# A change to a kernel

A Trainium2 kernel in raw Bass. Each change is traced through the code before it is run; then its result is given, and at the end why.

## The inputs

From the reference program:

~~~python
kernel_name = 'mk_gps_d1_gnn_r8_a27c6f'
~~~

The reference program's inputs, by name, type and shape:

~~~text
x: float32 [12500, 256]
src: int32 [212500]
dst: int32 [212500]
edge_weight: float32 [212500]
L0_gnn_W1: float32 [256, 256]
L0_gnn_b1: float32 [256]
L0_gnn_W2: float32 [256, 256]
L0_gnn_b2: float32 [256]
L0_mix_Wq: float32 [256, 256]
L0_mix_Wk: float32 [256, 256]
L0_mix_Wv: float32 [256, 256]
L0_mix_Wm: float32 [256, 256]
L0_mix_W1: float32 [512, 512]
L0_mix_W2: float32 [512, 256]
L0_mix_g1: float32 [256]
L0_mix_b1: float32 [256]
L0_mix_g2: float32 [256]
L0_mix_b2: float32 [256]
L0_ffn_gate_w: float32 [256, 8]
L0_ffn_gate_b: float32 [8]
L0_ffn_w1: float32 [8, 256, 1024]
L0_ffn_b1: float32 [8, 1024]
L0_ffn_w2: float32 [8, 1024, 256]
L0_ffn_b2: float32 [8, 256]
~~~

## The kernel

This version passes the check below. Parts that the changes do not touch are left out, as marked.

~~~python
import concourse.bass as bass
from concourse import mybir
from contextlib import ExitStack
import numpy as np
F32 = mybir.dt.float32
I32 = mybir.dt.int32
U8 = mybir.dt.uint8
ALU = mybir.AluOpType
ACT = mybir.ActivationFunctionType
AX = mybir.AxisListType
P = 128
N = 12500
# ... lines 13 to 15 left out
GROUP = 4
TURN = 4
SUB = 2
BANKS = TURN // SUB
SLOTS = GROUP * TURN
TURNS = -(-E // (P * SLOTS))
NCH = TURNS * SLOTS
NT = TURNS
NP = NT * P
WIN = 64
# ... lines 26 to 32 left out
KVS = P + 1
F1 = 512
NE = 8
F = 1024
FC = F // P
CAP = -(-5 * N // (4 * NE))
ROWS = -(-CAP // P) * P
TB = 256
TRASH = NE * ROWS
XW = D + 2
ZERO = -(-(TRASH // P) // TURNS)
PB = 2
PSLOTS = 4
ST = 2
SETS = 7
PAIR = 2
LAG = 8
UNITS = 2 * -(-N // (2 * P))
# ... lines 51 to 56 stand in the diff
assert 1 << LOG_WIN == WIN and 1 << LOG_TB == TB and NP >= N and TURNS % 2 == 0 and NT % (PB * PSLOTS) == 0
assert UNITS % (SETS * ST) == 0 and UNITS % 2 == 0 and LAG % 2 == 0 and UNITS > TURNS - LAG
def wait_apart(engine, semaphore, value, passed):
    engine.wait_ge(semaphore, value)
    engine.sem_inc(passed, 1)
def semaphores(nc, ctx, suffix=""):
    taken = []
    def sem(name):
        taken.append(nc.alloc_semaphore(name=f"{name}{suffix}"))
        return taken[-1]
    def clear():
        nc.clear_and_free_semaphores(taken)
        nc.all_engine_barrier()
    ctx.callback(clear)
    return sem
class Memory:
# ... lines 73 to 78 stand in the diff
            body(i, u)
    with engine.Fori(peeled, loops) as i:
        for u in range(2):
            body(i, u)
def before_first(i, u, n):
    return isinstance(i, int) and 2 * i + u < n
def prepare(nc, m):
    with ExitStack() as ctx:
        def sb(name, shape, dt):
            return ctx.enter_context(nc.sbuf_tensor(name, shape, dt))
        sem = semaphores(nc, ctx)
        rows = sb("ln_rows", [P, PSLOTS, PB, D], F32)
# ... lines 91 to 95 left out
        dst_rows = sb("dst_rows", [TURNS, TURN, GROUP * P], I32)
        low = sb("low", [TURNS, TURN], I32)
        high = sb("high", [TURNS, TURN], I32)
        span = sb("span", [TURNS, TURN], I32)
        more = sb("more", [TURNS, 2], I32)
        least = sb("least", [TURNS, 1], I32)
        taken = sb("taken", [TURNS, 1], I32)
        dst_i = sb("dst_i", [P, NCH], I32)
        dst_f = sb("dst_f", [P, NCH], F32)
        low_all = sb("low_all", [P, TURNS * TURN], I32)
        low_f = sb("low_f", [P, TURNS * TURN], F32)
        more_row = sb("more_row", [1, TURNS, 2], I32)
        early = sb("early", [1, 1], I32)
# ... lines 109 to 111 left out
        iota_i = sb("iota_i", [P, WIN], I32)
        node_i = sb("node_i", [P, NT], I32)
# ... lines 114 to 133 left out
        xn_blocks = m.xn[0:NP, :].rearrange("(b p j) f -> b p j f", p=P, j=PB)
        n_blocks = NT // PB
        loops = n_blocks // PSLOTS
        consts = [
# ... lines 138 to 147 left out
            (m.wgt[:, 0:NCH], m.in_wgt),
        ]
        with nc.Block("prepare") as block:
            @block.sync
            def _(sp):
                sp.dma_start(dst_rows[:, :, :],
                             m.in_dst_rows.rearrange("t (g e) -> t g e", g=TURN)).then_inc(edges_loaded, 16)
                sp.dma_start(dst_i[:, :], m.in_dst).then_inc(edges_loaded, 16)
                for s in range(PSLOTS):
                    sp.dma_start(rows[:, s, :, :], x_blocks[s]).then_inc(x_loaded[s], 16)
                with sp.Fori(1, loops) as i:
                    for s in range(PSLOTS):
                        sp.wait_ge(xn_done, i * PSLOTS + (s + 1 - PSLOTS))
                        sp.dma_start(rows[:, s, :, :],
                                     x_blocks[bass.ds(i * PSLOTS + s, 1)].rearrange("b p j f -> (b p) j f")
                                     ).then_inc(x_loaded[s], 16)
                for to, of in consts:
                    sp.dma_start(to, of).then_inc(consts_loaded, 16)
                sp.wait_ge(consts_loaded, 16 * len(consts))
            @block.scalar
            def _(act):
                def store(i, s):
                    act.wait_ge(xn_done, i * PSLOTS + s + 1)
                    act.dma_start(xn_blocks[bass.ds(i * PSLOTS + s, 1)].rearrange("b p j f -> (b p) j f"),
                                  normed[:, s, :, :]).then_inc(xn_stored[s], 16)
                act.wait_ge(eps_set, 1)
                with act.Fori(0, loops) as i:
                    for s in range(PSLOTS):
# ... lines 176 to 178 left out
                        if s:
                            store(i, s - 1)
                    store(i, PSLOTS - 1)
                act.wait_ge(zero_set, 1)
                act.dma_start(m.xn[NP:NP + P, :], m.zeros[:, 0:D]).then_inc(pad_stored, 16)
                act.wait_ge(pad_stored, 16)
                for s in range(PSLOTS):
                    act.wait_ge(xn_stored[s], 16 * loops)
            @block.gpsimd
            def _(pool):
# ... lines 189 to 202 left out
                pool.dma_start(low_all[:, :],
                             m.low_dram.rearrange("(o t) g -> o (t g)", o=1).to_broadcast([P, TURNS * TURN])
                             ).then_inc(spans_back, 16)
                pool.dma_start(m.table[0:1, :, 0:TURN],
# ... lines 207 to 210 left out
            def _(dve):
# ... lines 212 to 228 left out
                def statistics(i, s):
                    dve.wait_ge(x_loaded[s], 16 * i + 16)
                    for j in range(PB):
                        last = nc.vector.bn_stats(stats[:, s, j, :], rows[:, s, j, :])
# ... lines 233 to 237 left out
                def normalise(i, s, first):
# ... lines 239 to 243 left out
                    for j in range(PB):
                        last = nc.vector.tensor_scalar(normed[:, s, j, :], rows[:, s, j, :], mv[:, s, j, 0:1],
# ... lines 246 to 256 left out
                with dve.Fori(2, loops) as i:
                    turn(i, False)
                normalise(loops - 1, PSLOTS - 1, False)
                dve.wait_ge(iotas_done, 4)
                nc.vector.tensor_copy(m.cols[:, :], iota_i[:, :]).then_inc(tables_done, 1)
                nc.vector.tensor_scalar(m.valid[:, :], node_i[:, :], float(N), None, ALU.is_lt).then_inc(tables_done, 1)
# ... lines 263 to 272 left out
                nc.vector.tensor_tensor(m.dst_rel[:, 0:NCH].rearrange("p (g c) -> p g c", c=GROUP),
                                        dst_f[:, :].rearrange("p (g c) -> p g c", c=GROUP),
                                        low_f[:, :].rearrange("p (g o) -> p g o", o=1)
                                        .to_broadcast([P, TURNS * TURN, GROUP]), ALU.subtract).then_inc(tables_done, 1)
                nc.vector.tensor_tensor_scan(more_sum[:, :], more_one[:, :], more_f[:, :], 0.0,
                                             ALU.mult, ALU.add).then_inc(tables_done, 1)
                dve.wait_ge(tables_done, 8)
                nc.vector.tensor_copy(m.table[0:1, :, TURN + 1], more_sum[:, :]).then_inc(tables_done, 1)
                nc.vector.tensor_tensor(m.table[0:1, :, TURN], more_sum[:, :], more_f[:, :],
                                        ALU.subtract).then_inc(tables_done, 1)
                nc.vector.memset(m.dst_rel[:, NCH:NCH + SLOTS], 0.0).then_inc(tables_done, 1)
                nc.vector.memset(m.wgt[:, NCH:NCH + SLOTS], 0.0).then_inc(tables_done, 1)
                dve.wait_ge(consts_loaded, 16 * len(consts))
                nc.vector.tensor_scalar(m.ln1_gh[:, :], m.ln1_gh[:, :], -0.5, None, ALU.mult).then_inc(tables_done, 1)
                nc.vector.tensor_scalar(m.ln2_gh[:, :], m.ln2_gh[:, :], -0.5, None, ALU.mult).then_inc(tables_done, 1)
# ... lines 288 to 294 stand in the diff
        sem = semaphores(nc, ctx, layer)
        def ps(name, a, b):
            bank = ctx.enter_context(nc.psum_tensor(f"{name}{layer}", [P, BANK], F32))
            return bank[:, 0:a * b].rearrange("p (a b) -> p a b", a=a)
        def shared(name, one, two):
            bank = ctx.enter_context(nc.psum_tensor(f"{name}{layer}", [P, BANK], F32))
            first = one[0] * one[1]
            return [of.rearrange("p (a b) -> p a b", a=a) for of, a in
                    ((bank[:, 0:first], one[0]), (bank[:, first:first + two[0] * two[1]], two[0]))]
        rows = sb("rows", [P, 2, SLOTS, D])
        sel = sb("sel", [P, 2, SLOTS, WIN])
        idx = sb("idx", [P, 2, SLOTS], I32)
# ... lines 307 to 313 stand in the diff
        sel_ready = sem("sel_ready")
        summed = sem("summed")
        added = sem("added")
        turn_added = sem("turn_added")
        agg_zeroed = sem("agg_zeroed")
        further_sel = sem("further_sel")
        further_sum = sem("further_sum")
        further_step = sem("further_step")
        further_steps = 1 + TURN
        mix = mixer(nc, m, sb, sem, ps, shared)
        dense = denser(nc, m, sb, sem, ps, shared)
        loops = TURNS // 2
        def window_products(g, u, before):
            for h in range(KD):
                for c in range(GROUP):
                    k = g * GROUP + c
                    last = nc.tensor.matmul(sums[:, g, h, :], rows[:, u, k, h * P:(h + 1) * P], sel[:, u, k, :],
                                            start=(c == 0), stop=(c == GROUP - 1))
                    if h == 0 and c == 0 and before is not None:
                        last.then_inc(before, 1)
            return last
        def selection(u):
            for k in range(SLOTS):
                last = nc.vector.tensor_scalar(sel[:, u, k, :], m.cols[:, :], rel_now[:, u, k:k + 1],
                                               wgt_now[:, u, k:k + 1], ALU.is_equal, ALU.mult)
            return last
        def add_window(g, at):
            window = m.agg[:, :, bass.ds(at, WIN)]
            return nc.vector.tensor_tensor(window, window, sums[:, g, :, :], ALU.add)
        with nc.Block(f"gather{layer}") as block:
            @block.sync
            def _(sp):
# ... lines 346 to 370 stand in the diff
            @block.gpsimd
            def _(pool):
                with pool.Fori(0, loops) as i:
# ... lines 374 to 380 stand in the diff
                            ).then_inc(rows_loaded[u][k // (GROUP * SUB)], 16)
            @block.vector
            def _(dve):
                def take(t, u):
                    nc.vector.tensor_copy(rel_now[:, u, :], m.dst_rel[:, bass.ds(t * SLOTS, SLOTS)]
                                          ).then_inc(rel_ready, 1)
                    nc.vector.tensor_copy(wgt_now[:, u, :], m.wgt[:, bass.ds(t * SLOTS, SLOTS)]
                                          ).then_inc(rel_ready, 1)
                    dve.wait_ge(rel_ready, 2 * t + 2)
                    selection(u).then_inc(sel_ready, 1)
                nc.vector.memset(m.agg[:, :, :], 0.0).then_inc(agg_zeroed, 1)
                mix.dve_begin(dve)
                dense.dve_begin(dve)
                take(0, 0)
                dve.wait_ge(agg_zeroed, 1)
                def turn(i, u):
                    t = 2 * i + u
                    dense.dve(dve, i, u, 0)
                    mix.dve(dve, i, u, 0)
                    if not before_first(i, u, 1):
                        dve.wait_ge(summed, t)
                        dve.sem_inc(m.passed, 1)
                    take(t + 1, 1 - u)
                    mix.dve(dve, i, u, 1)
                    dense.dve(dve, i, u, 1)
# ... lines 406 to 417 stand in the diff
                            nc.vector.tensor_scalar(rel_now[:, u, :], rel_now[:, u, :], float(-WIN), None,
                                                    ALU.add).then_inc(further_step, 1)
                            dve.wait_ge(further_step, further_steps * w + 1)
                            selection(u).then_inc(further_sel, 1)
                            dve.wait_ge(further_sum, w + 1)
                            for g in range(TURN):
                                at = low[g] + (w - first + 1) * WIN
                                inside = at <= SPARE
                                at = dve.snap(inside * at + (1 - inside) * SPARE).with_bounds(min_val=0, max_val=SPARE)
                                add_window(g, at).then_inc(further_step, 1)
                                wait_apart(dve, further_step, further_steps * w + g + 2, m.passed)
                    dve.sem_inc(turn_added, 1)
                    mix.dve(dve, i, u, 3)
                two_by_two(dve, loops, turn, dense.peeled)
# ... lines 432 to 434 left out
            def _(act):
# ... lines 436 to 443 left out
                two_by_two(act, loops, turn, dense.peeled)
                mix.act_end(act)
                dense.act_end(act, turn_added)
            @block.tensor
            def _(pe):
                pe.sem_inc(rows_used[0], 1)
                mix.pe_begin(pe)
                dense.pe_begin(pe)
                def turn(i, u):
                    t = 2 * i + u
                    first, end = load_values(nc, mybir.EngineType.PE, m.table[0:1, bass.ds(t, 1), TURN:TURN + 2], NP)
                    mix.pe(pe, i, u, 0)
                    if not before_first(i, u, 1):
                        wait_apart(pe, turn_added, t, m.pe_passed)
# ... lines 458 to 464 stand in the diff
                        if g == TURN - 2:
                            dense.pe(pe, i, u)
                    last.then_inc(summed, 1)
                    with pe.If(first < end):
                        with pe.Fori(first, end) as w:
                            pe.wait_ge(further_sel, w + 1)
                            for g in range(TURN):
                                last = window_products(g, u, None)
                            last.then_inc(further_sum, 1)
                    mix.pe(pe, i, u, TURN)
                two_by_two(pe, loops, turn, dense.peeled)
# ... lines 476 to 478 left out
def dense_first(nc, m, sb, sem, ps, shared):
# ... lines 480 to 497 left out
    def copy_nodes(act, j, u, n):
        nc.scalar.copy(nodes[:, :, :], m.agg[:, :, bass.ds(n * P, P)]).then_inc(nodes_ready, 1)
# ... lines 500 to 520 left out
    def store(sp, j, u, n):
        sp.wait_ge(h_ready, 2 * j + (u + 1))
        sp.dma_start(m.h1[bass.ds(n * P, P), :], h[:, u, :]).then_inc(h_stored[u], 16)
    def due(i, u):
        return not before_first(i, u, LAG)
    def left(engine):
        return [engine.value_load(m.again[0:1, k:k + 1], min_val=0, max_val=half) for k in range(2)]
    behind = LAG // 2
    def load_weights(sp):
        sp.dma_start(w_g1[:, :, :], m.in_w_g1.rearrange("(k p) n -> p k n", p=P)).then_inc(weights_loaded, 16)
        sp.dma_start(b_g1[:, :], m.in_b_g1.rearrange("(o n) -> o n", o=1).to_broadcast([P, D])
                     ).then_inc(weights_loaded, 16)
    def sp(sp, i, u):
        if due(i, u):
            store(sp, i - behind, u, 2 * (i - behind) + u)
    def sp_end(sp):
        for n in range(TURNS - LAG, UNITS):
            store(sp, n // 2, n % 2, n)
        for u in range(2):
            sp.wait_ge(h_stored[u], 16 * half)
        first, end = left(sp)
        with sp.If(first < end):
            with sp.Fori(first, end) as r:
                for u in range(2):
                    store(sp, half + r, u, 2 * r + u)
            for u in range(2):
                sp.wait_ge(h_stored[u], 16 * UNITS)
    def pe_begin(pe):
        pe.wait_ge(weights_loaded, 32)
        pe.sem_inc(m.pe_passed, 1)
    def pe(pe, i, u):
        if due(i, u):
            product(pe, i - behind, u)
# ... lines 554 to 556 left out
        first, end = left(pe)
# ... lines 558 to 564 left out
    def dve(dve, i, u, place):
        j = i - behind
        if place == 0 and not before_first(i, u, LAG + 1):
            past = (j, 0) if u else (j - 1, 1)
            elu(dve, *past, before_first(i, u, LAG + 3))
# ... lines 570 to 576 left out
        first, end = left(dve)
# ... lines 578 to 582 left out
    def act(act, i, u, place, turn_added):
        if due(i, u):
            if place == 0:
                act.wait_ge(turn_added, 2 * i + u)
                copy_nodes(act, i - behind, u, 2 * (i - behind) + u)
            if place == 2:
                exponential(act, i - behind, u)
# ... lines 590 to 594 left out
        first, end = left(act)
# ... lines 596 to 601 left out
    dense.load_weights, dense.sp, dense.sp_end = load_weights, sp, sp_end
# ... lines 603 to 606 left out
def keys_values(nc, m, sb, sem, ps, shared):
    mix = Memory()
# ... lines 609 to 615 left out
    values = sb("values", [P, KD, KVS])
# ... lines 617 to 632 left out
    def load(sp, t, u):
        sp.dma_start(tile[:, u, :], m.xn[bass.ds(t * P, P), :]).then_inc(tile_loaded[u], 16)
    def load_weights(sp):
        for to, of in ((w_k, m.in_w_k), (w_v, m.in_w_v)):
            sp.dma_start(to[:, :, :], of.rearrange("(k p) n -> p k n", p=P)).then_inc(weights_loaded, 16)
    def free(sp, i, u):
# ... lines 639 to 643 left out
    def pe(pe, i, u, place):
# ... lines 645 to 656 left out
        if place == 3:
            pe.wait_ge(keys_ready, t + 1)
            pe.wait_ge(values_ready, 2 * t + 2)
            for h in range(KD):
                nc.tensor.matmul(total[:, h, :], keys[:, h * P:(h + 1) * P], values[:, h, :], start=False, stop=False)
# ... lines 662 to 673 left out
    def act(act, i, u, place):
# ... lines 675 to 677 left out
        act.dma_start(m.xe[bass.ds(t * (ZERO * P), ZERO * P), :].rearrange("(p n) f -> p n f", p=P),
# ... lines 679 to 683 left out
        nc.scalar.copy(values[:, :, 0:P], proj[1][:, 0, :].rearrange("p (k n) -> p k n", k=KD)).then_inc(values_ready, 1)
        nc.scalar.copy(values[:, :, P:KVS],
                       m.valid[:, bass.ds(t, 1)].rearrange("p (o n) -> p o n", o=1).to_broadcast([P, KD, 1])
# ... lines 687 to 689 left out
    def after():
        with nc.Block("kv") as block:
            @block.vector
            def _(dve):
                dve.wait_ge(total_done, 1)
                nc.vector.memset(m.kv[:, :, :], 0.0).then_inc(kv_zeroed, 1)
                dve.wait_ge(kv_zeroed, 1)
                for j in range(HC):
                    head = slice(j * HD, (j + 1) * HD)
                    nc.vector.tensor_scalar(m.kv[head, :, head], total[head, :, head], 1.0 / N, None, ALU.mult)
                    nc.vector.tensor_copy(m.kv[head, :, P + j:P + j + 1], total[head, :, P:KVS]).then_inc(kv_done, 1)
# ... lines 701 to 707 stand in the diff
def attend(nc, m, sb, sem, ps, shared):
    mix = Memory()
    tile = sb("tile", [P, 2, D])
    xt = sb("xt", [P, 2, KD, P])
    q_min = sb("q_min", [P, KD, P])
    queries = q_min
    den = sb("den", [P, KD, HC])
    inv = sb("inv", [P, KD, HC])
    msg = sb("msg", [P, D])
    msg_t = sb("msg_t", [P, KD, P])
    norm_t = msg_t
# ... lines 719 to 754 left out
    base_ready = sem("base_ready")
    scaled_ready = sem("scaled_ready")
    mixed = sem("mixed")
    stored = [sem(f"mix_stored{u}_") for u in range(2)]
    result_free = [sem(f"result_free{u}_") for u in range(2)]
    ln_step = [sem(f"ln_step{n}_") for n in range(2)]
    var_ready = [sem(f"var_ready{n}_") for n in range(2)]
    log_ready = [sem(f"log_ready{n}_") for n in range(2)]
    guess_ready = [sem(f"guess_ready{n}_") for n in range(2)]
    inv_sd_ready = [sem(f"inv_sd_ready{n}_") for n in range(2)]
    def load(sp, t, u):
# ... lines 766 to 783 stand in the diff
            last = nc.tensor.transpose(tile_ps[:, h, :], tile[:, u, h * P:(h + 1) * P], m.ident[:, :])
        last.then_inc(tile_turned, 1)
    def project_queries(pe, t, u):
        pe.wait_ge(xt_ready, t + 1)
        for h in range(KD):
            for k in range(KD):
                last = nc.tensor.matmul(query_ps[:, h, :], m.w_q[:, k, h * P:(h + 1) * P], xt[:, u, k, :],
                                        start=(k == 0), stop=(k == KD - 1))
        last.then_inc(query_projected, 1)
    def mlp_output(pe, t):
        pe.wait_ge(hidden_ready, t + 1)
        for o in range(F1 // P):
# ... lines 796 to 801 left out
    def pe(pe, i, u, place):
        t = 2 * i + u
        if place == 1:
# ... lines 805 to 808 left out
            if not before_first(i, u, 1):
# ... lines 810 to 820 left out
        if place == 4:
# ... lines 822 to 827 left out
            for o in range(F1 // P):
                for k in range(2 * KD):
                    of = xt[:, u, k, :] if k < KD else norm_t[:, k - KD, :]
                    last = nc.tensor.matmul(hidden_ps[:, o, :], m.w_1[:, k, o * P:(o + 1) * P], of,
# ... lines 832 to 871 left out
    def dve(dve, i, u, place):
# ... lines 873 to 877 left out
        if place == 1:
            dve.wait_ge(num_ready, t + 1)
            nc.vector.tensor_scalar(den[:, :, :], num_ps[:, :, P:KVW], ATT_EPS, 1.0 / N,
# ... lines 881 to 888 left out
            if not before_first(i, u, 1):
                output_variance(dve, t - 1)
        if place == 2:
            if not before_first(i, u, 1):
# ... lines 893 to 917 left out
    def act(act, i, u, place):
        t = 2 * i + u
        if place == 0:
            if not before_first(i, u, 1):
                guess_sd(act, t - 1, 1)
            act.wait_ge(msg_turned, t + 1)
            nc.scalar.copy(msg_t[:, :, :], turn_ps[:, :, :]).then_inc(msg_t_ready, 1)
            copy_tile(act, t + 1, 1 - u)
        if place == 1:
            guess_sd(act, t, 0)
        if place == 2:
            act.wait_ge(norm_turned, t + 1)
            for h in range(KD):
                nc.scalar.activation(norm_t[:, h, :], turn_ps[:, h, :], ACT.Identity, scale=m.ln1_gh[:, h:h + 1],
                                     bias=m.ln1_b[:, h:h + 1]).then_inc(norm_t_ready, 1)
            exp_query(act, t + 1)
            act.wait_ge(hidden_done, t + 1)
# ... lines 935 to 941 stand in the diff
    mix.load_weights = lambda sp: None
    mix.after = lambda: None
    return mix
def dense_second(nc, m, sb, sem, ps, shared):
    dense = Memory()
    w_g2 = sb("w_g", [P, KD, D])
    b_g2 = sb("b_g", [P, D])
    nodes = sb("agg_nodes", [P, KD, P])
    x_in = sb("x_in", [P, 2, D])
    mix_in = sb("mix_in", [P, 2, D])
    pre = sb("pre", [P, D])
# ... lines 953 to 985 left out
    behind = LAG // 2
# ... lines 987 to 991 left out
    def copy_nodes(act, j, u, n):
        nc.scalar.copy(nodes[:, :, :], m.agg[:, :, bass.ds(n * P, P)]).then_inc(nodes_ready, 1)
# ... lines 994 to 1007 left out
    def gate_products(pe, j, u, first):
        c = count(j, u)
        if not first:
            wait_apart(pe, logits_ready, c, m.pe_passed)
# ... lines 1012 to 1063 left out
    def take_logits(dve, j, u, n):
        dve.wait_ge(logits_done, count(j, u) + 1)
        nc.vector.tensor_tensor(m.logits[:, bass.ds(n, 1), :], logit_ps[:, :, :],
                                m.gate_b[:, :].rearrange("p (o e) -> p o e", o=1), ALU.add).then_inc(logits_ready, 1)
    def load(sp, j, u, n, fresh):
        if not fresh:
            sp.wait_ge(x2_ready, count(j, u) - 1)
        sp.dma_start(x_in[:, u, :], m.x[bass.ds(n * P, P), :]).then_inc(x_loaded[u], 16)
        sp.dma_start(mix_in[:, u, :], m.mix[bass.ds(n * P, P), :]).then_inc(mix_loaded[u], 16)
    def store(sp, j, u, n):
        sp.wait_ge(x2_ready, count(j, u) + 1)
        sp.dma_start(m.x2[bass.ds(n * P, P), :], x2[:, u, :]).then_inc(x2_stored[u], 16)
        sp.dma_start(m.out[bass.ds(n * P, P), :], x2[:, u, :]).then_inc(x2_stored[u], 16)
        sp.wait_ge(xf_ready, count(j, u) + 1)
        sp.dma_start(m.xf[bass.ds(n * P, P), :], xf[:, u, :]).then_inc(xf_stored[u], 16)
    def since(i, u, turns):
        return not before_first(i, u, turns)
    def left(engine):
        return [engine.value_load(m.again[0:1, k:k + 1], min_val=0, max_val=half) for k in range(2)]
    def load_weights(sp):
        sp.dma_start(w_g2[:, :, :], m.in_w_g2.rearrange("(k p) n -> p k n", p=P)).then_inc(weights_loaded, 16)
        sp.dma_start(b_g2[:, :], m.in_b_g2.rearrange("(o n) -> o n", o=1).to_broadcast([P, D])
                     ).then_inc(weights_loaded, 16)
    def exchange(sp, j, u, started):
        if started:
            before = pair(j, u, 1)
            store(sp, *before, count(*before))
        after = pair(j + 1, u, 1)
        load(sp, *after, count(*after), not started or (isinstance(j, int) and count(*after) < 2))
    def sp(sp, i, u):
        if since(i, u, LAG - 1):
            exchange(sp, i - behind, u, since(i, u, LAG + 1))
    def sp_end(sp):
        for c in range(TURNS - LAG, UNITS):
            if c < UNITS - 1:
                exchange(sp, c // 2, c % 2, True)
            else:
                store(sp, (c - 1) // 2, (c - 1) % 2, c - 1)
        store(sp, half - 1, 1, UNITS - 1)
# ... lines 1103 to 1105 left out
        first, end = left(sp)
        with sp.If(first < end):
            with sp.Fori(first, end) as r:
                for u in range(2):
                    load(sp, half + r, u, 2 * r + u, False)
                    store(sp, half + r, u, 2 * r + u)
# ... lines 1112 to 1114 left out
    def pe_begin(pe):
        pe.wait_ge(weights_loaded, 32)
        pe.sem_inc(m.pe_passed, 1)
    def pe_step(pe, j, u, c):
        if c is None or 3 <= c < UNITS + 3:
            gate_products(pe, *pair(j, u, 3), c == 3)
        if c is None or 2 <= c < UNITS + 2:
            if c is None or c >= 3:
                wait_apart(pe, pre_ready, count(j, u) if c is None or c < UNITS else UNITS, m.pe_passed)
            turn_rows(pe, *pair(j, u, 2))
        elif c == 1:
            wait_apart(pe, pre_ready, 1, m.pe_passed)
# ... lines 1127 to 1130 left out
    def pe(pe, i, u):
        if since(i, u, LAG):
            pe_step(pe, i - behind, u, number(i, u))
# ... lines 1134 to 1136 left out
        first, end = left(pe)
# ... lines 1138 to 1158 left out
    def dve(dve, i, u, place):
        if since(i, u, LAG):
            dve_step(dve, i - behind, u, number(i, u), place)
# ... lines 1162 to 1165 left out
        first, end = left(dve)
# ... lines 1167 to 1183 left out
    def act(act, i, u, place, turn_added):
        if since(i, u, LAG):
            if place == 0:
                act.wait_ge(turn_added, 2 * i + u)
            act_step(act, i - behind, u, number(i, u), place)
# ... lines 1189 to 1193 left out
        first, end = left(act)
# ... lines 1195 to 1202 left out
    dense.load_weights, dense.sp, dense.sp_end = load_weights, sp, sp_end
# ... lines 1204 to 1207 left out
def route(nc, m):
    with ExitStack() as ctx:
        def sb(name, shape, dt=F32):
            return ctx.enter_context(nc.sbuf_tensor(name, shape, dt))
        sem = semaphores(nc, ctx)
# ... lines 1213 to 1217 left out
        most = sb("most", [P, NT])
# ... lines 1219 to 1221 left out
        first = sb("first", [P, NT])
# ... lines 1223 to 1230 left out
        left_i = sb("left_i", [P, NE], I32)
        left_f = sb("left_f", [P, NE])
        spare_i = sb("spare_i", [P, NT], I32)
        spare_f = sb("spare_f", [P, NT])
        blocks_i = sb("blocks_i", [1, NE], I32)
# ... lines 1236 to 1245 left out
        def by_tile(of):
            return of.rearrange("p (j o) -> p j o", o=1).to_broadcast([P, NT, NE])
        def by_expert(of):
            return of.rearrange("p (o e) -> p o e", o=1).to_broadcast([P, NT, NE])
        with nc.Block("route") as block:
# ... lines 1251 to 1266 left out
            def _(dve):
# ... lines 1268 to 1272 left out
                link(nc.vector.tensor_reduce(most[:, :], m.logits[:, :, :], AX.X, ALU.max))
                nc.vector.tensor_tensor(m.logits[:, :, :], m.logits[:, :, :], by_tile(most[:, :]),
# ... lines 1275 to 1324 left out
def scatter(nc, m):
    with ExitStack() as ctx:
        def sb(name, shape, dt=F32):
            return ctx.enter_context(nc.sbuf_tensor(name, shape, dt))
        sem = semaphores(nc, ctx)
        rows = sb("s_rows", [P, SETS, ST, XW])
        row_now = sb("row_now", [P, SETS, ST], I32)
        rows_loaded = [sem(f"s_rows_loaded{u}") for u in range(SETS)]
        row_ready = [sem(f"s_row_ready{u}") for u in range(SETS)]
        scattered = [sem(f"scattered{u}") for u in range(SETS)]
        loops = UNITS // (SETS * ST)
        xf_blocks = m.xf.rearrange("(b j p) f -> b p j f", p=P, j=ST)
        with nc.Block("scatter") as block:
            @block.sync
            def _(sp):
                for u in range(SETS):
                    sp.dma_start(rows[:, u, :, 0:D], xf_blocks[u]).then_inc(rows_loaded[u], 16)
                with sp.Fori(1, loops) as i:
                    for u in range(SETS):
                        sp.wait_ge(scattered[u], 16 * ST * i)
                        sp.dma_start(rows[:, u, :, 0:D],
                                     xf_blocks[bass.ds(SETS * i + u, 1)].rearrange("b p j f -> (b p) j f")
                                     ).then_inc(rows_loaded[u], 16)
            @block.vector
            def _(dve):
                def take(b, u):
                    nc.vector.tensor_copy(rows[:, u, :, D], m.token[:, bass.ds(b * ST, ST)])
                    nc.vector.tensor_copy(rows[:, u, :, D + 1], m.prob[:, bass.ds(b * ST, ST)])
                    nc.vector.tensor_copy(row_now[:, u, :], m.row[:, bass.ds(b * ST, ST)]).then_inc(row_ready[u], 1)
                for u in range(SETS):
                    take(u, u)
                with dve.Fori(1, loops) as i:
# ... lines 1357 to 1360 left out
            def _(pool):
                with pool.Fori(0, loops) as i:
                    for u in range(SETS):
                        pool.wait_ge(row_ready[u], i + 1)
                        pool.sem_inc(m.pool_passed, 1)
                        wait_apart(pool, rows_loaded[u], 16 * i + 16, m.pool_passed)
                        for j in range(ST):
                            nc.gpsimd.indirect_dma_start(
                                out=m.xe, out_offset=bass.IndirectOffsetOnAxis(ap=row_now[:, u, j:j + 1], axis=0),
                                in_=rows[:, u, j, :], in_offset=None).then_inc(scattered[u], 16)
                for u in range(SETS):
                    pool.wait_ge(scattered[u], 16 * ST * loops)
                    pool.sem_inc(m.pool_passed, 1)
def experts(nc, m):
    with ExitStack() as ctx:
        def sb(name, shape, dt=F32):
            return ctx.enter_context(nc.sbuf_tensor(name, shape, dt))
        sem = semaphores(nc, ctx)
        def ps(name, n):
            return ctx.enter_context(nc.psum_tensor(name, [P, BANK], F32))[:, 0:n]
# ... lines 1381 to 1398 left out
        target_i = sb("target_i", [P, TT], I32)
        spare_i = sb("spare_row_i", [P, TT], I32)
# ... lines 1401 to 1405 left out
        assert N + (TB >> LOG_SPARE) <= UNITS * P
# ... lines 1407 to 1425 left out
        def bounds(engine, e):
            return [engine.value_load(m.blocks[0:1, bass.ds(e, 1), k], min_val=0, max_val=NE * ROWS // TB)
                    for k in range(2)]
        def rows_of(of, e, n, first):
            at = (e * ROWS + (n - first) * TB).with_bounds(min_val=0, max_val=(NE * ROWS - TB))
            return of[bass.ds(at, TB), :].rearrange("(j p) f -> p j f", p=P)
        def blocks_of(engine, ii, u, body):
            e = 2 * ii + u
            first, end = bounds(engine, e)
            with engine.Fori(first, end) as n:
                body(e, u, ii, n, first)
            return end
        def each(engine, body):
            with engine.Fori(0, NE // 2) as ii:
                for u in range(2):
                    blocks_of(engine, ii, u, body)
        with nc.Block("experts") as block:
            @block.gpsimd
            def _(pool):
                def load(e, u):
                    one = bass.ds(e, 1)
# ... lines 1447 to 1454 left out
                def move(n):
                    wait_apart(pool, target_ready, n + 1, m.pool_passed)
                    for tt in range(TT):
                        nc.gpsimd.indirect_dma_start(
                            out=x2[:, tt, :], out_offset=None, in_=m.x2,
                            in_offset=bass.IndirectOffsetOnAxis(ap=target_i[:, tt:tt + 1], axis=0)
                        ).then_inc(x2_gathered, 16)
                    wait_apart(pool, result_ready, n + 1, m.pool_passed)
                    for tt in range(TT):
                        nc.gpsimd.indirect_dma_start(
                            out=m.out, out_offset=bass.IndirectOffsetOnAxis(ap=target_i[:, tt:tt + 1], axis=0),
# ... lines 1466 to 1468 left out
                for u in range(2):
                    load(u, u)
# ... lines 1471 to 1475 left out
                with pool.Fori(0, NE // 2 - 1) as ii:
                    for u in range(2):
                        end = move_all(ii, u)
                        wait_apart(pool, target_ready, end + 1, m.pool_passed)
                        load(2 * ii + (2 + u), u)
# ... lines 1481 to 1484 left out
            def _(sp):
                def load(e, u, ii, n, first):
                    sp.wait_ge(turned, n + 1)
                    wait_apart(sp, ids_taken, n + 1, m.sp_passed)
                    sp.dma_start(tokens[:, :, :], rows_of(m.xe, e, n, first)).then_inc(tokens_loaded, 16)
                each(sp, load)
# ... lines 1491 to 1495 left out
                wait_apart(sp, out_free, end + 2, m.sp_passed)
# ... lines 1497 to 1543 left out
            def _(dve):
# ... lines 1545 to 1584 left out
                dve.sem_inc(y_taken, TT)
                dve.sem_inc(ids_taken, 1)
                dve.wait_ge(setup, 2)
                nc.vector.tensor_scalar(spare_i[:, :], spare_i[:, :], LOG_SPARE, None,
                                        ALU.arith_shift_right).then_inc(setup, 1)
                dve.wait_ge(setup, 3)
                nc.vector.tensor_scalar(spare_f[:, :], spare_i[:, :], float(N + 1), None, ALU.add).then_inc(setup, 1)
                nc.vector.memset(scaled[:, :, :], 0.0).then_inc(y_scaled, TT)
                dve.wait_ge(setup, 4)
                nc.vector.tensor_scalar(target_i[:, :], spare_f[:, :], -1.0, None, ALU.add).then_inc(target_ready, 1)
                each(dve, block_of)
                first, end = bounds(dve, NE - 1)
# ... lines 1597 to 1603 stand in the diff
    m.xn = scratch("xn", [NP + P, D], F32)
    m.h1 = scratch("h1", [UNITS * P, D], F32)
    m.mix = scratch("mix", [NP, D], F32)
    m.x2 = scratch("x2", [UNITS * P, D], F32)
    m.xe = scratch("xe", [TRASH + NP, XW], F32)
    m.xf = scratch("xf", [UNITS * P, D], F32)
    m.low_dram = scratch("low_dram", [TURNS, TURN], I32)
    m.more_dram = scratch("more_dram", [TURNS, 2], I32)
    with ExitStack() as ctx:
        def sb(name, shape, dt=F32):
            return ctx.enter_context(nc.sbuf_tensor(name, shape, dt))
        m.passed = ctx.enter_context(nc.semaphore("passed"))
        m.pool_passed = ctx.enter_context(nc.semaphore("pool_passed"))
        m.pe_passed = ctx.enter_context(nc.semaphore("pe_passed"))
        m.sp_passed = ctx.enter_context(nc.semaphore("sp_passed"))
        m.act_passed = ctx.enter_context(nc.semaphore("act_passed"))
        m.xe_zeroed = ctx.enter_context(nc.semaphore("xe_zeroed"))
        m.wgt = sb("wgt", [P, NCH + SLOTS])
        m.dst_rel = sb("dst_rel", [P, NCH + SLOTS])
        m.table = sb("table", [1, TURNS, TURN + 2], I32)
        m.again = sb("again", [1, 2], I32)
# ... lines 1625 to 1632 left out
        m.w_m = sb("w_m", [P, KD, D])
        m.w_1 = sb("w_1", [P, 2 * KD, F1])
        m.w_2 = sb("w_2", [P, F1 // P, D])
        m.ln1_gh = sb("ln1_gh", [P, KD])
        m.ln2_gh = sb("ln2_gh", [P, D])
        m.ln1_b = sb("ln1_b", [P, KD])
        m.ln2_b = sb("ln2_b", [P, D])
        m.gate_w = sb("gate_w", [P, KD, NE])
        m.gate_b = sb("gate_b", [P, NE])
        m.blocks = sb("blocks", [1, NE, 2], I32)
        m.kv = sb("kv", [P, KD, KVW])
        m.logits = sb("logits", [P, NT, NE])
# ... lines 1645 to 1652 stand in the diff
        route(nc, m)
        scatter(nc, m)
        experts(nc, m)
def kernel(x, src, dst, edge_weight, L0_gnn_W1, L0_gnn_b1, L0_gnn_W2, L0_gnn_b2, L0_mix_Wq, L0_mix_Wk, L0_mix_Wv,
           L0_mix_Wm, L0_mix_W1, L0_mix_W2, L0_mix_g1, L0_mix_b1, L0_mix_g2, L0_mix_b2, L0_ffn_gate_w, L0_ffn_gate_b,
           L0_ffn_w1, L0_ffn_b1, L0_ffn_w2, L0_ffn_b2):
    import concourse.bacc as bacc
    from concourse.bass_utils import run_bass_kernel_spmd as run
    nc = bacc.Bacc("TRN2", target_bir_lowering=False, num_devices=1)
    def padded(a, n, value=0):
        a = np.asarray(a)
        return np.concatenate([a, np.full((n - a.shape[0],) + a.shape[1:], value, a.dtype)])
    def columns(a):
        return np.ascontiguousarray(a.reshape(NCH, P).T)
    dst_padded = padded(dst, NCH * P, N - 1)
# ... lines 1668 to 1673 stand in the diff
        "gnn_W1": L0_gnn_W1, "gnn_b1": L0_gnn_b1, "gnn_W2": L0_gnn_W2, "gnn_b2": L0_gnn_b2,
        "mix_Wq": L0_mix_Wq, "mix_Wk": L0_mix_Wk, "mix_Wv": L0_mix_Wv, "mix_Wm": L0_mix_Wm,
        "mix_W1": L0_mix_W1, "mix_W2": L0_mix_W2,
        "mix_g1": np.asarray(L0_mix_g1).reshape(KD, P).T, "mix_b1": np.asarray(L0_mix_b1).reshape(KD, P).T,
        "mix_g2": L0_mix_g2, "mix_b2": L0_mix_b2,
        "gate_w": L0_ffn_gate_w, "gate_b": L0_ffn_gate_b,
        "ffn_w1": L0_ffn_w1, "ffn_b1": np.asarray(L0_ffn_b1).reshape(NE, FC, P).transpose(2, 0, 1),
        "ffn_w2": L0_ffn_w2, "ffn_b2": L0_ffn_b2,
    }
    arrays = {f"in_{k}": np.ascontiguousarray(v) for k, v in arrays.items()}
    ins = [nc.dram_tensor(k, v.shape, mybir.dt.from_np(v.dtype), kind="ExternalInput").ap() for k, v in arrays.items()]
    out = nc.dram_tensor("out", (UNITS * P, D), F32, kind="ExternalOutput").ap()
# ... lines 1686 to 1688 left out
    return run(nc, [arrays], core_ids=[0]).results[0]["out"][:N]
SCRATCH_KIND = "Internal"
~~~

## The check

Each version is built for the chip and then run in the instruction-level simulator with its race detector on. The run must end, and the outputs must be finite and agree with the reference within bounds. A version can fail by a data race, a semaphore race, a deadlock, NaN or inf, wrong values, a read of memory that it has not written, or a refusal by the build. The simulator fills memory that was never written with NaN and refuses most reads of bytes that still belong to an earlier tile.

## Change 1, to the kernel above

~~~diff
--- before.py
+++ after.py
@@ -51,6 +51,8 @@
 SPARE = UNITS * P
 AGG = SPARE + WIN
 TABLES = "natural_log_exp_and_others"
+NEAR = 16
+HALF_ROWS = P // 2
 LOG_WIN = 6
 LOG_TB = 8
 LOG_SPARE = 3
@@ -73,6 +75,9 @@
     pass
 def load_values(nc, engine, of, most):
     return nc.values_load_multi_w_load_instructions(of, engines=(engine,), min_val=0, max_val=most)[1]
+def load_rows(nc, engine, of, most):
+    values = nc.values_load_multi_w_load_instructions(of, engines=(engine,))[1]
+    return [value.with_bounds(min_val=0, max_val=most) for value in values]
 def two_by_two(engine, loops, body, peeled=1):
     for i in range(peeled):
         for u in range(2):
@@ -288,7 +293,7 @@
                 nc.vector.tensor_scalar(m.ln2_b[:, :], m.ln2_b[:, :], -1.0, None, ALU.add).then_inc(tables_done, 1)
                 wait_apart(dve, early_ready, 2, m.passed)
                 dve.wait_ge(tables_done, 15)
-def gather(nc, m, layer, source, mixer, denser):
+def gather(nc, m, layer, source, mixer, denser, by_row):
     with ExitStack() as ctx:
         def sb(name, shape, dt=F32):
             return ctx.enter_context(nc.sbuf_tensor(f"{name}{layer}", shape, dt))
@@ -307,7 +312,12 @@
         rel_now = sb("rel_now", [P, 2, SLOTS])
         wgt_now = sb("wgt_now", [P, 2, SLOTS])
         sums = ps("sums", TURN * KD, WIN).rearrange("p (g k) w -> p g k w", g=TURN)
+        near_idx = sb("near_idx", [1, P], I32) if by_row else None
+        far = [SLOTS, SLOTS - 1 if by_row else SLOTS]
+        last_bank = [16 * (far[u] - GROUP * SUB) for u in range(2)]
         idx_loaded = [sem(f"idx_loaded{u}_") for u in range(2)]
+        near_idx_loaded = sem("near_idx_loaded")
+        near_loaded = sem("near_loaded")
         rows_loaded = [[sem(f"rows_loaded{u}{b}_") for b in range(BANKS)] for u in range(2)]
         rows_used = [sem(f"rows_used{u}_") for u in range(2)]
         rel_ready = sem("rel_ready")
@@ -346,25 +356,48 @@
                 for u in range(2):
                     sp.dma_start(idx[:, u, :], m.in_src[u]).then_inc(idx_loaded[u], 16)
                     mix.load(sp, u, u)
+                if by_row:
+                    sp.dma_start(near_idx[:, :], m.in_src_rows[SLOTS + far[1]:SLOTS + SLOTS, :]).then_inc(near_idx_loaded, 16)
                 mix.load_weights(sp)
                 dense.load_weights(sp)
+                def near_rows(j, u):
+                    if u == 0:
+                        sp.wait_ge(rows_used[1], j + 1)
+                        wait_apart(sp, near_idx_loaded, 16 * j + 16, m.sp_passed)
+                    for k in range(u * HALF_ROWS, (u + 1) * HALF_ROWS, NEAR):
+                        ids = load_rows(nc, mybir.EngineType.SP, near_idx[0:1, k:k + NEAR], N - 1)
+                        for n in range(NEAR):
+                            sp.dma_start(rows[k + n:k + n + 1, 1, SLOTS - 1, :], source[bass.ds(ids[n], 1), :]
+                                         ).then_inc(near_loaded, 16)
+                    if u == 1:
+                        at = j * (2 * SLOTS) + (3 * SLOTS + far[1])
+                        sp.dma_start(near_idx[:, :], m.in_src_rows[bass.ds(at, 1), :]).then_inc(near_idx_loaded, 16)
                 def turn(i, u):
-                    sp.wait_ge(rows_loaded[u][BANKS - 1], 16 * GROUP * SUB * i)
+                    sp.wait_ge(rows_loaded[u][BANKS - 1], last_bank[u] * i)
                     sp.dma_start(idx[:, u, :], m.in_src[bass.ds(2 * i + u, 1)].rearrange("o p c -> (o p) c")
                                  ).then_inc(idx_loaded[u], 16)
+                    if by_row:
+                        near_rows(i - 1, u)
                     mix.free(sp, i - 1, u)
                     mix.load(sp, 2 * i + u, u)
                     mix.store(sp, i - 1, u)
                     dense.sp(sp, i - 1, u)
+                    mix.release(sp, i - 1, u)
                 for i in range(1, dense.peeled):
                     for u in range(2):
                         turn(i, u)
                 with sp.Fori(dense.peeled, loops) as i:
                     for u in range(2):
                         turn(i, u)
+                if by_row:
+                    for u in range(2):
+                        near_rows(loops - 1, u)
+                    wait_apart(sp, near_idx_loaded, 16 * loops + 16, m.sp_passed)
                 mix.load_past(sp)
                 for u in range(2):
+                    mix.store(sp, loops - 1, u)
                     dense.sp(sp, loops - 1, u)
+                    mix.release(sp, loops - 1, u)
                 mix.stored(sp)
                 dense.sp_end(sp)
                 sp.wait_ge(m.xe_zeroed, 16 * TURNS)
@@ -374,7 +407,7 @@
                     for u in range(2):
                         pool.wait_ge(idx_loaded[u], 16 * i + 16)
                         wait_apart(pool, rows_used[u], i + 1, m.pool_passed)
-                        for k in range(SLOTS):
+                        for k in range(far[u]):
                             nc.gpsimd.indirect_dma_start(
                                 out=rows[:, u, k, :], out_offset=None, in_=source,
                                 in_offset=bass.IndirectOffsetOnAxis(ap=idx[:, u, k:k + 1], axis=0)
@@ -406,12 +439,12 @@
                     mix.dve(dve, i, u, 2)
                     dense.dve(dve, i, u, 2)
                     low = load_values(nc, mybir.EngineType.DVE, m.table[0:1, bass.ds(t, 1), 0:TURN], N - 1)
+                    first, end = load_values(nc, mybir.EngineType.DVE, m.table[0:1, bass.ds(t, 1), TURN:TURN + 2], NP)
                     wait_apart(dve, summed, t + 1, m.passed)
                     for g in range(TURN):
                         if g or not before_first(i, u, 1):
                             dve.wait_ge(added, t * TURN + g)
                         add_window(g, low[g]).then_inc(added, 1)
-                    first, end = load_values(nc, mybir.EngineType.DVE, m.table[0:1, bass.ds(t, 1), TURN:TURN + 2], NP)
                     wait_apart(dve, added, t * TURN + TURN, m.passed)
                     with dve.If(first < end):
                         with dve.Fori(first, end) as w:
@@ -458,7 +491,10 @@
                     wait_apart(pe, sel_ready, t + 1, m.pe_passed)
                     for g in range(TURN):
                         if g % SUB == 0:
-                            pe.wait_ge(rows_loaded[u][g // SUB], 16 * GROUP * SUB * (i + 1))
+                            pe.wait_ge(rows_loaded[u][g // SUB],
+                                       (16 * GROUP * SUB if g < TURN - SUB else last_bank[u]) * (i + 1))
+                        if by_row and u == 1 and g == TURN - 1:
+                            wait_apart(pe, near_loaded, 16 * P * (i + 1), m.pe_passed)
                         last = window_products(g, u, rows_used[1 - u] if g == 0 else None)
                         if g < TURN - 1:
                             mix.pe(pe, i, u, 1 + g)
@@ -701,7 +737,7 @@
                 dve.wait_ge(kv_done, HC)
     mix.load, mix.free, mix.pe_begin, mix.pe, mix.pe_end = load, free, pe_begin, pe, pe_end
     mix.dve, mix.act, mix.after = dve, act, after
-    mix.store = lambda sp, i, u: None
+    mix.store = mix.release = lambda sp, i, u: None
     mix.load_weights = load_weights
     mix.load_past = mix.stored = mix.dve_begin = mix.act_begin = mix.dve_end = mix.act_end = lambda engine: None
     return mix
@@ -766,18 +802,27 @@
         sp.dma_start(tile[:, u, :], m.xn[bass.ds(t * P, P), :]).then_inc(tile_loaded[u], 16)
     def free(sp, i, u):
         sp.wait_ge(base_ready, 2 * i + (u + 1))
-    def store(sp, i, u):
+    def behind(i, u):
+        return (i, 0) if u else (i - 1, 1)
+    def store_tile(sp, i, u):
         t = 2 * i + u
         sp.wait_ge(mixed, t + 1)
         sp.dma_start(m.mix[bass.ds(t * P, P), :], result[:, u, :]).then_inc(stored[u], 16)
+    def free_result(sp, i, u):
         sp.wait_ge(stored[u], 16 * i + 16)
         sp.sem_inc(result_free[u], 1)
+    def store(sp, i, u):
+        if not before_first(i, u, 1):
+            store_tile(sp, *behind(i, u))
+    def release(sp, i, u):
+        if not before_first(i, u, 1):
+            free_result(sp, *behind(i, u))
     def load_past(sp):
         free(sp, TURNS // 2 - 1, 0)
         load(sp, TURNS, 0)
     def all_stored(sp):
-        for u in range(2):
-            store(sp, TURNS // 2 - 1, u)
+        store_tile(sp, TURNS // 2 - 1, 1)
+        free_result(sp, TURNS // 2 - 1, 1)
     def turn_tile(pe, t, u, i):
         pe.wait_ge(tile_loaded[u], 16 * i + 16)
         for h in range(KD):
@@ -935,7 +980,7 @@
             nc.scalar.activation(hidden[:, :, :], hidden_ps[:, :, :], ACT.Relu).then_inc(hidden_ready, 1)
     def act_end(act):
         guess_sd(act, TURNS - 1, 1)
-    mix.load, mix.free, mix.store, mix.stored = load, free, store, all_stored
+    mix.load, mix.free, mix.store, mix.release, mix.stored = load, free, store, release, all_stored
     mix.pe_begin, mix.pe, mix.pe_end = pe_begin, pe, pe_end
     mix.dve_begin, mix.dve, mix.dve_end = dve_begin, dve, dve_end
     mix.act_begin, mix.act, mix.act_end, mix.load_past = act_begin, act, act_end, load_past
@@ -1597,7 +1642,7 @@
                 finish(end)
 def program(nc, ins, out, scratch):
     m = Memory()
-    (m.x, m.in_src, m.in_dst, m.in_dst_rows, m.in_wgt, m.in_w_g1, m.in_b_g1, m.in_w_g2, m.in_b_g2,
+    (m.x, m.in_src, m.in_src_rows, m.in_dst, m.in_dst_rows, m.in_wgt, m.in_w_g1, m.in_b_g1, m.in_w_g2, m.in_b_g2,
      m.in_w_q, m.in_w_k, m.in_w_v, m.in_w_m, m.in_w_1, m.in_w_2, m.in_ln1_g, m.in_ln1_b, m.in_ln2_g, m.in_ln2_b,
      m.in_gate_w, m.in_gate_b, m.w_e1, m.in_b_e1, m.w_e2, m.in_b_e2) = ins
     m.out = out
@@ -1645,8 +1690,8 @@
         prepare(nc, m)
         with ExitStack() as agg_ctx:
             m.agg = agg_ctx.enter_context(nc.sbuf_tensor("agg", [P, KD, AGG], F32))
-            gather(nc, m, 1, m.xn, keys_values, dense_first)
-            gather(nc, m, 2, m.h1, attend, dense_second)
+            gather(nc, m, 1, m.xn, keys_values, dense_first, True)
+            gather(nc, m, 2, m.h1, attend, dense_second, False)
         m.row = sb("row_of", [P, NT], I32)
         m.token = sb("token", [P, NT])
         m.prob = sb("prob", [P, NT])
@@ -1668,6 +1713,7 @@
     arrays = {
         "x": padded(x, NP),
         "src": padded(src, NCH * P).reshape(TURNS, SLOTS, P).transpose(0, 2, 1),
+        "src_rows": padded(src, (NCH + 2 * SLOTS) * P).reshape(NCH + 2 * SLOTS, P),
         "dst": columns(dst_padded),
         "dst_rows": dst_padded.reshape(TURNS, SLOTS * P),
         "edge_weight": columns(padded(edge_weight, NCH * P)),
~~~

### Trace

1. The hunks, in the diff's order.
- Constants `NEAR = 16`, `HALF_ROWS = 64`.
- `load_rows`: register loads, bounds attached afterwards.
- `gather(..., by_row)`: new `near_idx` [1,128], `far`, `last_bank`, and the semaphores `near_idx_loaded` and `near_loaded`.
- SP block: new `near_rows`, changed `rows_loaded` wait, `mix.release`, new tail.
- Pool: `range(far[u])`.
- DVE: the load of `first, end` moves above the `summed` wait.
- PE: changed bank wait, new wait on `near_loaded`.
- `keys_values`: empty `release`. `attend`: store split into `store` and `release`, one turn later.
- `program` and `kernel`: new input `src_rows`; layer 1 gets True, layer 2 False.

2. Sizes. N = 12500 gives UNITS = 2·49 = 98. NP >= N needs TURNS >= 98, NT % 8 == 0 makes it a multiple of 8, and UNITS > TURNS − 8 needs TURNS < 106. So TURNS = 104, loops = 52, NCH = 1664.

3. Are the right rows fetched? Input `src` places edge (t·16+k)·128+p at partition p, slot k. `src_rows` row r holds edges 128r..128r+127. The first load is `[SLOTS + far[1]:SLOTS + SLOTS]`, row 31: turn 1, slot 15. After trip j, `at = 32j + 63`, which is turn 2j+3, slot 15. For j = 51, at = 1695, and the array has 1664 + 32 = 1696 rows. That last load is padding and in bounds. The dict order (x, src, src_rows, dst) matches the unpacking.

4. Counts on the gather side. For u = 1 the pool issues k = 0..14. Bank 0 gets 8·16 = 128 and bank 1 gets 7·16 = 112 per trip. `last_bank[1] = 16*(15-8)` = 112 and `last_bank[0]` = 128. SP waits `last_bank[u] * i`; PE waits `128 * (i + 1)` for g = 0 and `last_bank[u] * (i + 1)` for g = 2. Layer 2 has far = [16, 16], so both are 128 as before. The counts agree.

5. Does every byte of `rows[:, 1, 15, :]` get written before it is read? u = 0 covers k = 0, 16, 32, 48 and u = 1 covers 64..112, each with 16 partitions: all 128. Each DMA adds 16 to `near_loaded`, so 2048 per trip. PE waits `16 * P * (i + 1)` = 2048(i+1) for u = 1, g = 3, just before slots 12..15 are multiplied. The full count of the only batch issued is required, so the Trainium skill's DMA warning about sharing a semaphore between DMAs in flight does not bite: it needs a later batch to supply increments early.

6. Can a later batch be issued early or overwrite rows still being read? `near_rows(j+1, 0)` waits `rows_used[1] >= j+2`. That increment rides on the first matmul of PE turn (j+1, 0), after PE passed its near wait for trip j and issued the g = 3 products of turn (j, 1). The TensorE page says matmuls complete in program order, so the old reads are over. The second half follows on the same SP, behind that wait. Neither a data race nor a semaphore race remains here.

7. `near_idx`: each load adds 16. `near_rows(j,0)` waits 16j+16 before reading; u = 1 reads the same content. The reload is issued after all eight register loads, whose values the preceding DMAs' addresses consume. At the end 1 + 52 loads give 848 = 16·52 + 16, the tail wait.

8. Can SP hang in layer 1? `near_rows(i, 1)` is called in SP turn (i+1, 1). What must SP pass first without help from PE turn (i,1), g = 3?
- SP turn (i+1, 0) calls `mix.free(i, 0)`, about turn (i,0) by its arguments (body left out), and `dense.sp(i, 0)`, waiting `h_ready` for that turn's unit. DVE runs the `elu` of `(j, 0)` in place 0 of turn (i,1), before that turn's sums are awaited. `dense.pe` also runs at g = 2, before the near wait.
- SP turn (i+1,1) then waits bank 1 of turn (i,1), which the pool fills after `rows_used[1] >= i+1`, raised at the start of PE turn (i,0).

First trip: SP(1,0) needs `rows_loaded[0][1] >= 128` and `rows_used[1] >= 1`; PE turn 0 gives the latter. Middle trip i = 20 has the same shape. Last: `near_rows(51,0)` needs 52, from PE turn (51,0), whose tile was loaded in SP(51,0); `near_rows(51,1)` has no wait and precedes `dense.sp(51, ...)`. No cycle is seen.

9. Layer 2 store order. SP turn τ now stores tile τ−3 instead of τ−2. Coverage: `store(0,0)` is skipped; `store(0,1)` stores tile 0; the loop ends with `store(50,1)`, tile 100; the tail stores 101 and 102, and `all_stored` 103. Each tile is stored and released once, provided peeled trips keep i an int; the definition of `peeled` is left out, but `since(..., LAG + 1)` needs several peeled trips in any case.

10. Does the later release starve the result buffer? `output_variance(dve, t - 1)` shows tile τ−1 is finished in DVE turn τ, and its slot needs tile τ−3 released, in SP turn τ. Before that release SP waits gathers and `base_ready` of turn τ−2, `mixed` for tile τ−3 (finished in turn τ−2), and `dense.sp`, which stores unit τ−11. `load` waits only `x2_ready >= τ-10`, the same units. Dense step c runs at turn c+8, and `turn_rows` takes unit c−2, so unit τ−11 is at that stage in turn τ−1, before turn τ. The body making `xf` is left out. At the tail, tile 103 needs 101 released, which follows unit 93 only. No dependency on the result awaiting release is visible.

11. Are `m.mix` reads still safe? SP τ loads unit τ−9 of `m.mix`; that tile's `stored` wait ended in SP τ−6. The first is τ = 9, tile 0, released in SP 3. `sp_end` runs after `mix.stored`. This closes on `sp.wait_ge(stored[u], 16 * i + 16)`.

12. Other operands. The move of `first, end` reads `m.table`, finished in `prepare`; it only lengthens two registers' lives. SP's row DMA is plain DRAM to SBUF, one partition, 1 KiB if D = 256, with no cast; legal on HWDGE. `m.xn` was fully stored in `prepare`. `near_idx` adds 512 bytes per partition, small.

13. `near_loaded` climbs to 2048·52 = 106496, far above the others here. Is there a ceiling? The 16-bit figure in the Trainium skill's DMA page is for descriptors per engine, not semaphore values; that page does not say a semaphore limit. Sixteen live SP registers per group are also unquantified. These stay as risks, not findings.

14. Weighing: index, counts, ordering and tails agree in both layers. The riskiest new access is SP's row write into `rows[..., 1, SLOTS - 1, :]`, closed by `sp.wait_ge(rows_used[1], j + 1)` on one side and PE's wait on `near_loaded` on the other. The remaining doubt is the large semaphore value and the unseen dense bodies. The forecast is a pass.

Verdict before the run: it passes the check (chance of passing: 77 in 100).

### Result

The version passed the check.

## Why change 1 passed

A near version deadlocked:

~~~text
DeadlockException: Deadlock detected!
simulate(): machine quiescent with 15 timeline(s) still parked — deadlock:
  Core 0: DVE waits for SP, SP waits for DVE.
  The program has branches, so an instruction said to be still to come may never run.
  Core 0: DVE is stuck at I-17397 (EventSemaphore, just before kernel.py:942): result_free1_2 (Sem152) is 51 and must be >= 52. SP I-13136 (EventSemaphore, just before kernel.py:808) would add 
~~~

From that version to this one:

~~~diff
--- before.py
+++ after.py
@@ -396,5 +396,7 @@
                 mix.load_past(sp)
                 for u in range(2):
+                    mix.store(sp, loops - 1, u)
                     dense.sp(sp, loops - 1, u)
+                    mix.release(sp, loops - 1, u)
                 mix.stored(sp)
                 dense.sp_end(sp)
@@ -820,7 +822,6 @@
         load(sp, TURNS, 0)
     def all_stored(sp):
-        for i, u in ((TURNS // 2 - 2, 1), (TURNS // 2 - 1, 0), (TURNS // 2 - 1, 1)):
-            store_tile(sp, i, u)
-            free_result(sp, i, u)
+        store_tile(sp, TURNS // 2 - 1, 1)
+        free_result(sp, TURNS // 2 - 1, 1)
     def turn_tile(pe, t, u, i):
         pe.wait_ge(tile_loaded[u], 16 * i + 16)
~~~

The change most easily breaks at layer 2's tail. Tile 103 reuses the result slot of tile 101, so DVE cannot finish it until SP releases 101. SP must do so before waiting for a dense unit that DVE makes only after getting that slot.

In the passing tail, `mix.store(sp, loops - 1, u)` for u = 0 stores tile 101. `dense.sp(sp, loops - 1, u)` then stores unit 93, and `mix.release` frees 101. Unit 94 waits until u = 1. By the printed schedule, `turn_rows` takes unit 93 in turn 103, the last.

The near version ran both `dense.sp` calls first and left tiles 101 to 103 to `all_stored`. SP then needed unit 94 while DVE needed tile 101. The message fits: `result_free1_2` "is 51 and must be >= 52". The loop releases odd tiles 1 to 99, which is 50; one seed in left-out lines likely makes 51, and the missing one is tile 101's. SP's own stuck wait is not in the printed part of the message; likely it is `x2_ready` or `xf_ready` for unit 94.

The rule, from code and message: a release must not stand behind a wait that needs it.

The trace in hindsight. The forecast was right. Step 10 decided it: tile 101's release "follows unit 93 only", and the recount agrees, since `dense.sp(51,0)` gives count 94 and stores the one before. It did not add that SP's wait for unit 94 is met only after that release, which is what the near version ran into. Steps 8 to 10 rested partly on left-out code: layer 1's `free` (step 8), the definition of `peeled` (step 9), and the lines that raise `base_ready` and make `xf` (step 10). The pass settles step 13's doubts for the build and simulator only: the count of 106496 and the sixteen loaded row ids were accepted. A chip run is not run.

To carry over. When a store and its buffer release move a turn later in a software pipeline, walk the tail's last turns and check that each release comes before any wait on work its consumer does only after getting that buffer.
